# A change to a kernel

A Trainium2 kernel in Tile. Each change is traced through the code before it is run; then its result is given, and at the end why.

## The inputs

The reference program's inputs, by name, type and shape:

~~~text
L0_attn_x: float32 [8, 512, 128]
L0_attn_W_attn: float32 [128, 384]
L0_attn_W_proj: float32 [128, 128]
L0_ffn_router_w: float32 [128, 8]
L0_ffn_w1: float32 [8, 128, 512]
L0_ffn_w2: float32 [8, 512, 128]
L0_c: float32 [8, 128]
L0_wmod: float32 [128, 768]
L1_attn_w_in: float32 [128, 384]
L1_attn_w_gate: float32 [128, 256]
L1_attn_b_gate: float32 [256]
L1_attn_amplitudes: float32 [16, 21]
L1_attn_sharpness: float32 [16, 21]
L1_attn_offsets: float32 [16, 21]
L1_ffn_g1: float32 [128]
L1_ffn_Wq: float32 [128, 128]
L1_ffn_Wdkv: float32 [128, 64]
L1_ffn_Wuk: float32 [64, 128]
L1_ffn_Wuv: float32 [64, 128]
L1_ffn_Wo: float32 [128, 128]
L1_ffn_g2: float32 [128]
L1_ffn_gate_w: float32 [128, 8]
L1_ffn_w1: float32 [8, 128, 256]
L1_ffn_w2: float32 [8, 256, 128]
L1_c: float32 [8, 128]
L1_wmod: float32 [128, 768]
~~~

## The kernel

This version passes the check below. Parts that the changes do not touch are left out, as marked.

~~~python
# ... lines 1 to 4 stand in the diff
from concourse import mybir
from concourse.masks import make_identity
from concourse._compat import with_exitstack
F32 = mybir.dt.float32
F32R = mybir.dt.float32r
BF16 = mybir.dt.bfloat16
I32 = mybir.dt.int32
U32 = mybir.dt.uint32
AF = mybir.ActivationFunctionType
ALU = mybir.AluOpType
AX = mybir.AxisListType
PSUM = bass.MemoryType.PSUM
DRAM = bass.MemoryType.DRAM
B, T, D = 8, 512, 128
P = 128
NB = T // P
HS = 8
NH = 16
NL = 64
NIT = 6
NE0, F0 = 8, 512
NE1, F1 = 8, 256
CAP = B * T // NE0
LAT = 64
NK = 21
class Ring:
    def __init__(self, items):
        self.items, self.n = items, 0
    def next(self):
# ... lines 34 to 41 stand in the diff
    def setup(self, first=0):
        nc, tc, ctx = self.nc, self.tc, self.ctx
        self.cp = cp = ctx.enter_context(tc.tile_pool(name="cp", bufs=1))
        self.dr = dr = ctx.enter_context(tc.tile_pool(name="dr", bufs=1, space=DRAM))
        self.ident = cp.tile([P, P], F32, name="ident")
        make_identity(nc, self.ident)
        self.mhalf = cp.tile([P, NB], F32, name="mhalf")
        nc.gpsimd.memset(self.mhalf, -0.5)
        self.cmask = cp.tile([P, 4], F32, name="cmask")
        nc.vector.tensor_reduce(
            self.cmask,
            self.ident.rearrange("p (r c) -> p c r", c=4),
            AX.X,
            ALU.add,
        )
        self.heads = cp.tile([NH, P], F32, name="heads")
        nc.vector.tensor_reduce(
            self.heads.rearrange("h (g d) -> h g d", d=HS),
            self.ident[:NH, :NH].unsqueeze(2).unsqueeze(3).to_broadcast([NH, NH, HS, 1]),
            AX.X,
            ALU.add,
        )
        self.first = first
        self.xd = [self.A["L0_attn_x"]] + [dr.tile([B, T, D], F32, name=f"x{n}d") for n in range(1, 4)] + [self.out]
    def load_x(self, pool, n, b, tag, bufs=1):
        t = pool.tile([P, NB, D], F32, tag=tag, name=f"{tag}{n}_{b}", bufs=bufs)
# ... lines 68 to 71 left out
    def pmul(self, out, in_, scalar):
        self.nc.gpsimd.tensor_scalar(out, in_, scalar, 0.0, ALU.mult, ALU.add)
    def modulation(self):
        nc, tc, cp = self.nc, self.tc, self.cp
        self.modd = [self.dr.tile([B, 6, D], F32, name=f"modd{l}") for l in range(2)]
        self.modT = cp.tile([P, 2, 2, B], F32, name="modT")
        with tc.tile_pool(name="mods", bufs=1) as sp, tc.tile_pool(name="modp", bufs=2, space=PSUM) as pp:
            for l in range(2):
                crow = sp.tile([B, D], F32, name=f"crow{l}")
# ... lines 81 to 83 left out
                e = sp.tile([B, D], F32, name=f"ce{l}")
                nc.scalar.activation(out=e, in_=crow, func=AF.Exp, scale=-1.0)
                nc.vector.tensor_scalar(e, e, 1.0, None, ALU.add)
                nc.vector.reciprocal(e, e)
                nc.vector.tensor_tensor(e, e, crow, ALU.mult)
                ps = pp.tile([P, 512], F32, tag="m", name=f"mp{l}")
                nc.tensor.transpose(ps[:, :B], e, self.ident[:B, :B])
                scT = sp.tile([P, B], F32, name=f"scT{l}")
                nc.vector.tensor_copy(scT, ps[:, :B])
                row = sp.tile([B, 6, D], F32, name=f"row{l}")
                for h in range(2):
                    pr = pp.tile([P, 512], F32, tag="m", name=f"mr{l}{h}")
                    nc.tensor.matmul(pr[:B, :384], lhsT=scT, rhs=wm[:, 384 * h : 384 * h + 384], start=True, stop=True)
                    nc.vector.tensor_copy(row[:, 3 * h : 3 * h + 3, :], pr[:B, :384].rearrange("p (a b) -> p a b", a=3))
                for j in (1, 4):
                    nc.vector.tensor_scalar(row[:, j, :], row[:, j, :], 1.0, None, ALU.add)
                sg = sp.tile([B, D], F32, name=f"sg{l}")
                ab = sp.tile([B, D], F32, name=f"ab{l}")
# ... lines 102 to 107 left out
                for j in range(2):
                    pt = pp.tile([P, 512], F32, tag="m", name=f"mt{l}{j}")
                    nc.tensor.transpose(pt[:, :B], row[:, j, :], self.ident[:B, :B])
                    nc.vector.tensor_copy(self.modT[:, l, j, :], pt[:, :B])
    def load_mod_bc(self, pool, l, b, j, n=1, bufs=2):
        t = pool.tile([P, n, D], F32, tag=f"mbc{j}", name=f"mbc{l}_{b}_{j}", bufs=bufs)
        self.nc.sync.dma_start(out=t, in_=self.modd[l][b : b + 1, j : j + n, :].to_broadcast([P, n, D]))
        return t
    def norm_stats(self, pool, src, eps, rms, key):
        nc = self.nc
        st = pool.tile([P, NB, 6], F32, tag="st", name=f"st{key}")
        mv = pool.tile([P, NB, 2], F32, tag="mv", name=f"mv{key}")
        for i in range(NB):
            nc.vector.bn_stats(st[:, i, :], src[:, i, :])
            nc.vector.bn_aggr(mv[:, i, :], st[:, i, :])
        r = pool.tile([P, 2, NB], F32, tag="rs", name=f"rs{key}")
        ve = pool.tile([P, NB], F32, tag="ve", name=f"ve{key}")
        if rms:
            nc.gpsimd.tensor_tensor(ve, mv[:, :, 0], mv[:, :, 0], ALU.mult)
            nc.gpsimd.tensor_tensor(ve, ve, mv[:, :, 1], ALU.add)
            nc.gpsimd.tensor_scalar(ve, ve, eps, None, ALU.add)
        else:
            nc.gpsimd.tensor_scalar(ve, mv[:, :, 1], eps, None, ALU.add)
# ... lines 131 to 135 left out
    def normalize(self, pool, src, eps, rms, key, tag="xn", bufs=1):
# ... lines 137 to 139 left out
        for i in range(NB):
            if rms:
                self.pmul(xn[:, i, :], src[:, i, :], r[:, 0, i : i + 1])
            else:
                nc.gpsimd.tensor_scalar(
                    xn[:, i, :], src[:, i, :], r[:, 0, i : i + 1], r[:, 1, i : i + 1], ALU.mult, ALU.add
                )
        return xn
    def transposed(self, pool, bank, xn, scale, bias, key, tag="hT"):
# ... lines 149 to 153 left out
        nc.scalar.activation(out=hT, in_=pt, func=AF.Identity, scale=scale, bias=bias)
        return hT
    def split(self, pool, src, key, tag, scale=1.0, n=T, bufs=1):
# ... lines 157 to 159 left out
        nc.scalar.activation(out=hi, in_=src, func=AF.Copy, scale=scale)
        nc.vector.scalar_tensor_tensor(lo, src, scale, hi.bitcast(F32), ALU.mult, ALU.subtract)
# ... lines 162 to 168 left out
    def l0_attn(self):
        nc, tc = self.nc, self.tc
        with ExitStack() as ctx:
            wp = ctx.enter_context(tc.tile_pool(name="a_w", bufs=1))
            wk = ctx.enter_context(tc.tile_pool(name="a_k", bufs=2))
            w1 = ctx.enter_context(tc.tile_pool(name="a_1", bufs=1))
            psum = ctx.enter_context(tc.tile_pool(name="a_p", bufs=2, space=PSUM))
            dr = ctx.enter_context(tc.tile_pool(name="a_d", bufs=2, space=DRAM))
# ... lines 177 to 197 left out
            def zeros(shape, dt, name, rows=None):
                t = wp.tile(shape, dt, name=name)
# ... lines 200 to 203 left out
            def ring(n, shape, dt, name):
                return Ring([zeros(shape, dt, f"{name}{i}") for i in range(n)])
            q4r = ring(3, [P, 4, T], F32R, "q4")
# ... lines 207 to 212 left out
            for r in k4r.items:
                for s in range(4):
                    nc.sync.dma_start(
                        out=r[96:104, s, :].bitcast(F32).rearrange("p (a l) -> p a l", l=NL),
                        in_=neg[96:104].unsqueeze(1).to_broadcast([8, T // NL, NL]),
# ... lines 218 to 238 left out
            S = [dict() for _ in range(B)]
            def prep(b):
                d = S[b]
# ... lines 242 to 246 left out
                d["q4"], d["k4"] = q4r.next(), k4r.next()
                nc.sync.dma_start(
                    out=d["q4"][96:104].bitcast(F32).rearrange("p s (a x) -> p (s a) x", x=P),
                    in_=zrow.unsqueeze(1).to_broadcast([8, 16, P]),
                )
                for t, (big, nm) in enumerate((("q4", "q"), ("k4", "k"))):
# ... lines 253 to 259 left out
                nc.vector.tensor_reduce(hl, hT.rearrange("p (l w) -> p l w", w=8), AX.X, ALU.add)
                for t, nm in enumerate(("q", "k")):
# ... lines 262 to 266 left out
                    l4 = (ql4r if t == 0 else kl4r).next()
                    f = d[nm + "f"] = wk.tile([P, 4, NL], F32, tag=nm + "f", name=f"{nm}f{b}", bufs=1)
                    nc.scalar.activation(
                        out=f[0:96], in_=pl[0:96, :256].rearrange("p (s l) -> p s l", s=4), func=AF.Copy, scale=0.125
# ... lines 271 to 281 left out
                d["vn"] = vnr.next()
                nc.scalar.copy(d["vn"][:, :, :, 0:16], pv.rearrange("p (j n d) -> p j n d", j=NB, n=8))
                d["klz"] = wk.tile([P, 4, 4, NL], F32R, tag="klz", bufs=3, name=f"klz{b}")
                d["qlz"] = wk.tile([P, 4, 4, NL], F32R, tag="qlz", name=f"qlz{b}", bufs=1)
                d["qlm"] = qlmr.next()
# ... lines 287 to 294 left out
            def mid(b):
                d = S[b]
                M = wk.tile([P, NB, 4, 4], F32, tag="M", name=f"M{b}")
                for i in range(NB):
                    for h in range(2):
                        ps = psF(f"lm{b}{i}{h}")
                        for s in range(2):
                            nc.tensor.matmul(
                                ps[:, 256 * s : 256 * s + 256],
                                lhsT=d["q4"][:, 2 * h + s, i * P : i * P + P],
# ... lines 305 to 308 left out
                        nc.vector.tensor_reduce(
                            M[:, i, 2 * h : 2 * h + 2, :],
                            ps.rearrange("p (s c l) -> p s c l", s=2, c=4),
# ... lines 312 to 316 left out
                for i in range(NB):
                    nc.vector.tensor_copy(ML[:, i, :, 0, :], M[:, i])
                    nc.vector.tensor_tensor(ML[:, i, :, 1, :], M[:, i], ML[:, i, :, 0, :].bitcast(F32), ALU.subtract)
# ... lines 320 to 325 left out
                nc.scalar.copy(MT, pt[0:32, :])
                for s in range(4):
                    nc.sync.dma_start(
                        out=d["q4"][96:104, s, :].bitcast(F32), in_=MT[8 * s : 8 * s + 8, :].bitcast(F32)
# ... lines 330 to 332 left out
                for n in range(8):
                    s, pp = n // 2, n % 2
                    ps = psF(f"nm{b}{n}")
# ... lines 336 to 374 left out
                for n in range(8):
                    nc.scalar.activation(
# ... lines 377 to 379 left out
                        bias=kx[:, 0, n : n + 1],
                        accum_out=kx[:, 1, n : n + 1],
# ... lines 382 to 418 left out
            def second(b):
                d = S[b]
                pn = psB(f"nv{b}")
                for h in range(2):
                    NT = w1.tile([P, NB, 512], F32, tag="NT", name=f"NT{b}{h}")
                    for j in range(NB):
                        ps = psB(f"n{b}{j}{h}")
# ... lines 426 to 464 left out
            def lmap(b):
                d = S[b]
                d["LT"] = []
                for h in range(2):
                    LT = wk.tile([P, 4, T], F32, tag="LT", name=f"LT{b}{h}")
                    for q in range(4):
                        s, pp = 2 * h + q // 2, q % 2
                        ps = psL(f"l{b}{h}{q}")
# ... lines 473 to 489 left out
            def iterate(b, its):
                d = S[b]
                for it in its:
                    last = it == NIT - 1
                    for h in range(2):
# ... lines 495 to 517 left out
                        if not last:
                            nc.scalar.copy(bx[0:64, :, 0:64], Sn[0:64, :, :NL])
                            nc.scalar.copy(bx[64:128, :, 64:128], Sn[64:128, :, :NL])
                        if it == 2:
# ... lines 522 to 525 left out
                            for a in range(2):
                                r, cc = slice(64 * a, 64 * a + 64), slice(64 * a, 64 * a + 64)
                                nc.vector.tensor_tensor(Sn[r, :, :NL], p4[r, :, cc], Sn[r, :, :NL], ALU.add)
                                self.pmul(Sn[r, :, :NL], Sn[r, :, :NL], 0.5)
                                nc.scalar.copy(bx[r, :, cc], Sn[r, :, :NL])
                        d["S"][h] = Sn
                        yield
            def inverse1(b):
                d = S[b]
                yield from self.beside(iterate(b, range(3, NIT)), lmap(b))
                z = zst.next()
                zv = z.rearrange("p n (a d o) -> p n a d o", a=2, o=2)
                for h in range(2):
                    pz = psi(f"p{b}{h}", 1)
                    for n in range(4):
                        nc.tensor.matmul(
                            pz[:, n, 0:8], lhsT=d["bdk"][:, 4 * h + n, :], rhs=d["S"][h][:, n, NL:72], start=True, stop=True
                        )
                    for a in range(2):
                        r = slice(64 * a, 64 * a + 64)
                        nc.vector.tensor_tensor(
                            zv[r, 4 * h : 4 * h + 4, a, :, 0],
                            pz[r, :, 0:8],
                            d["rd"][r, 4 * h : 4 * h + 4].unsqueeze(2).to_broadcast([64, 4, 8]),
# ... lines 550 to 553 left out
            def finish(b):
                d = S[b]
                mb = self.load_mod_bc(wk, 0, b, 2)
                xr = self.load_x(wk, 0, b, "xr")
                num = wk.tile([P, T], F32, tag="num", name=f"num{b}", bufs=1)
                den = dr.tile([NH, T], F32, tag="den", name=f"den{b}")
                for h in range(2):
                    py = psL(f"y{b}{h}")
                    for q in range(4):
                        nc.tensor.matmul(
                            py[32 * q : 32 * q + 32, :],
                            lhsT=d["z"][:, 4 * h + q, :],
                            rhs=d["LT"][h][:, q, :],
                            start=True,
                            stop=True,
                        )
                    ys = wk.tile([P, T], F32, tag="ys", name=f"ys{b}{h}")
                    nc.scalar.copy(ys, py)
                    nc.sync.dma_start(out=num[64 * h : 64 * h + 64, :], in_=ys[0:128:2, :])
                    nc.sync.dma_start(out=den[8 * h : 8 * h + 8, :], in_=ys[1:128:16, :])
                    yield
                yield from self.divide(wk, dr, psL, num, den, b)
                yT = num
                yield
                wg = wk.tile([P, D], F32, tag="wg", name=f"wg{b}")
                nc.vector.tensor_tensor(wg, wpj, mb[:, 0, :], ALU.mult)
                po = psL(f"o{b}")
                for i in range(NB):
                    nc.tensor.matmul(po[:, i * P : i * P + P], lhsT=yT[:, i * P : i * P + P], rhs=wg, start=True, stop=True)
                nc.vector.tensor_tensor(xr, xr, po.rearrange("p (i d) -> p i d", i=NB), ALU.add)
                self.store_x(xr, 1, b)
                yield
            def front(b):
                yield from prep(b)
                yield from mid(b)
            def back(b):
                yield from second(b)
                yield from inverse0(b)
            def last(b):
                yield from inverse1(b)
                yield from finish(b)
            self.pipeline([front, back, last])
    @staticmethod
    def beside(*gens):
        gens = list(gens)
        while gens:
            for g in list(gens):
                try:
                    next(g)
# ... lines 603 to 605 left out
    def l0_ffn(self):
        nc, tc = self.nc, self.tc
        with ExitStack() as ctx:
            wp = ctx.enter_context(tc.tile_pool(name="b_w", bufs=1))
            wk = ctx.enter_context(tc.tile_pool(name="b_k", bufs=2))
            psum = ctx.enter_context(tc.tile_pool(name="b_p", bufs=2, space=PSUM))
            dr = ctx.enter_context(tc.tile_pool(name="b_d", bufs=1, space=DRAM))
# ... lines 613 to 642 left out
            carry = wp.tile([P, B + 1, NE0], F32, name="carry")
            nc.vector.memset(carry[:, 0, :], 0.0)
            slotg = wp.tile([P, B, NB], I32, name="slotg")
            gk = wp.tile([P, B, NB], F32, name="gk")
            def bc8(ap):
                return ap.unsqueeze(2).to_broadcast([P, NB, NE0])
            def route(b):
# ... lines 650 to 652 left out
                bd = lambda j: mb[:, j : j + 1, :].to_broadcast([P, NB, D])
                nc.vector.tensor_tensor(h, xn, bd(1), ALU.mult)
                nc.vector.tensor_tensor(h, h, bd(0), ALU.add)
# ... lines 656 to 667 left out
                nc.scalar.activation(out=q[:, 1], in_=q[:, 0], func=AF.Exp)
                nc.vector.tensor_reduce(t[:, 1, :], q[:, 1], AX.X, ALU.add)
# ... lines 670 to 685 left out
                nc.vector.tensor_tensor(carry[:, b + 1, :], tot, carry[:, b, :], ALU.add)
                nc.vector.tensor_tensor(
                    q[:, 0], pos, carry[:, b : b + 1, :].to_broadcast([P, NB, NE0]), ALU.add
                )
                nc.vector.tensor_tensor(q[:, 0], q[:, 0], oh, ALU.mult)
                nc.vector.tensor_reduce(t[:, 0, :], q[:, 0], AX.X, ALU.add)
                nc.vector.tensor_scalar(t[:, 3, :], t[:, 0, :], float(CAP), None, ALU.is_lt)
                nc.vector.tensor_tensor(gk[:, b, :], t[:, 1, :], t[:, 3, :], ALU.mult)
                nc.vector.tensor_scalar(t[:, 2, :], t[:, 2, :], -float(CAP), float(NE0 * CAP), ALU.mult, ALU.add)
                g = wk.tile([P, 2, NB], F32, tag="rg", name=f"rg{b}")
                nc.vector.scalar_tensor_tensor(g[:, 0, :], t[:, 0, :], float(CAP - 1), t[:, 2, :], ALU.min, ALU.add)
                nc.vector.tensor_copy(slotg[:, b, :], g[:, 0, :])
                nc.vector.tensor_scalar(t[:, 3, :], t[:, 3, :], -float(2 * SL), float(2 * SL), ALU.mult, ALU.add)
                nc.vector.tensor_tensor(g[:, 1, :], g[:, 0, :], t[:, 3, :], ALU.add)
                slots = wk.tile([P, NB], I32, tag="slots", name=f"slots{b}")
                nc.vector.tensor_copy(slots, g[:, 1, :])
                for i in range(NB):
                    nc.gpsimd.indirect_dma_start(
                        out=ebuf,
                        out_offset=bass.IndirectOffsetOnAxis(ap=slots[:, i : i + 1], axis=0),
# ... lines 706 to 711 left out
            for b in range(B):
                for _ in route(b):
                    pass
# ... lines 715 to 736 left out
            for b in range(B):
# ... lines 738 to 750 left out
                nc.vector.tensor_tensor(xr, xr, y, ALU.add)
                self.store_x(xr, 2, b)
    def l1_attn(self):
        nc, tc = self.nc, self.tc
        with ExitStack() as ctx:
            wp = ctx.enter_context(tc.tile_pool(name="c_w", bufs=1))
            wk = ctx.enter_context(tc.tile_pool(name="c_k", bufs=2))
            dr = ctx.enter_context(tc.tile_pool(name="c_d", bufs=2, space=DRAM))
# ... lines 759 to 773 left out
            bias = self.tisa_bias(wp)
            psum = ctx.enter_context(tc.tile_pool(name="c_p", bufs=2, space=PSUM))
            bank = lambda tag, bufs: lambda key: psum.tile([P, 512], F32, tag=tag, name=f"{tag}{key}", bufs=bufs)
            psP, psS, psZ, psA = bank("p", 1), bank("s", 3), bank("z", 3), bank("a", 1)
            st = self.stacks(wp, dr, 4, 4)
            v4r = self.value_ring(wp, 3)
            S = [dict() for _ in range(B)]
            def norm(b):
                S[b]["xn"] = self.normalize(wk, self.load_x(wk, 2, b, "xi"), 1e-5, False, f"c{b}", bufs=2)
                yield
            def prep(b):
                d = S[b]
                xn = d.pop("xn")
                sc, bi = self.modT[:, 1, 1, b : b + 1], self.modT[:, 1, 0, b : b + 1]
                hT = self.transposed(wk, psP, xn, sc, bi, f"c{b}")
                yield
                pr = psP(f"r{b}")
                for i in range(NB):
                    j = NB - 1 - i
                    nc.tensor.matmul(pr[:, j * P : j * P + P], lhsT=xn[:, i, :], rhs=flip, start=True, stop=True)
                hR = wk.tile([P, T], F32, tag="hR", name=f"hR{b}", bufs=1)
                nc.scalar.activation(out=hR, in_=pr, func=AF.Identity, scale=sc, bias=bi)
                yield
                for t, (nm, h) in enumerate((("q", hT), ("k", hR))):
                    pq = psP(f"{nm}{b}")
                    nc.tensor.matmul(pq, lhsT=wqk[t], rhs=h, start=True, stop=True)
                    hi, lo = self.split(wk, pq, f"c{b}", nm, scale=isq if t == 0 else 1.0)
                    d[nm] = self.put_parts(st, nm, (hi, lo, hi) if t == 0 else (hi, hi, lo))
                    yield
                pv = psP(f"v{b}")
                for j in range(NB):
                    nc.tensor.matmul(
                        pv[:, j * P : j * P + P], lhsT=hR[:, j * P : j * P + P], rhs=wnat[:, D : 2 * D], start=True, stop=True
                    )
                d["v4"] = v4r.next()
                nc.scalar.copy(
                    d["v4"].rearrange("p j h (d o) -> p j h d o", o=4)[:, :, :, :, 0],
# ... lines 811 to 878 stand in the diff
                mb = self.load_mod_bc(wk, 1, b, 2)
                oT = d["num"]
                yield from self.divide(wk, dr, psP, oT, d["den"], f"c{b}")
                yield
                hga = wk.tile([P, D], F32, tag="hga", name=f"hga{b}")
                nc.vector.tensor_scalar(hga, mb[:, 0, :], 0.5, None, ALU.mult)
                for h in range(2):
                    pg = psP(f"g{b}{h}")
                    p3 = pg.rearrange("p (i x) -> p i x", i=2)
                    for i in range(2):
                        nc.tensor.matmul(p3[:, i, :], lhsT=one1, rhs=bgate, start=True, stop=False)
                        nc.tensor.matmul(
                            p3[:, i, :], lhsT=oT[:, (2 * h + i) * P : (2 * h + i) * P + P], rhs=wgate, start=False, stop=True
                        )
                    tg = wk.tile([P, 2, D], F32, tag="tg", name=f"tg{b}{h}")
                    nc.scalar.activation(out=tg, in_=p3[:, :, D:], func=AF.Tanh, scale=0.5)
                    nc.vector.scalar_tensor_tensor(tg, tg, 1.0, p3[:, :, :D], ALU.add, ALU.mult)
                    nc.gpsimd.tensor_tensor(tg, tg, hga.unsqueeze(1).to_broadcast([P, 2, D]), ALU.mult)
                    nc.gpsimd.tensor_tensor(xr[:, 2 * h : 2 * h + 2, :], xr[:, 2 * h : 2 * h + 2, :], tg, ALU.add)
# ... lines 898 to 904 stand in the diff
            self.moe_in = [dict() for _ in range(B)]
            dm = ctx.enter_context(self.tc.tile_pool(name="m_d", bufs=1, space=DRAM))
            self.mla(mp, dm)
            self.moe(mp)
    def mla(self, mp, dm):
        nc, tc = self.nc, self.tc
        with ExitStack() as ctx:
            wp = ctx.enter_context(tc.tile_pool(name="d_w", bufs=1))
            wk = ctx.enter_context(tc.tile_pool(name="d_k", bufs=2))
            dr = ctx.enter_context(tc.tile_pool(name="d_d", bufs=2, space=DRAM))
            psum = ctx.enter_context(tc.tile_pool(name="d_p", bufs=2, space=PSUM))
            bank = lambda tag, bufs: lambda key: psum.tile([P, 512], F32, tag=tag, name=f"{tag}{key}", bufs=bufs)
            psP, psS, psZ, psA = bank("p", 1), bank("s", 3), bank("z", 3), bank("a", 1)
            isq = 1.0 / math.sqrt(HS)
            A = self.A
            def load(name, shape, src, eng=nc.sync, pool=wp):
                t = pool.tile(shape, F32, name=name)
                eng.dma_start(out=t, in_=src)
                return t
# ... lines 924 to 942 left out
            st = self.stacks(wp, dr, 4, 4)
            v4r = self.value_ring(wp, 3)
            S = self.moe_in
            def norm(b):
                d = S[b]
                mb = d["mb"] = self.load_mod_bc(wk, 1, b, 3, 3, 5)
                bd = lambda j: mb[:, j : j + 1, :].to_broadcast([P, NB, D])
                xn = self.normalize(wk, self.load_x(wk, 3, b, "xi", 1), 1e-5, False, f"d{b}")
                h = d["h"] = wk.tile([P, NB, D], F32, tag="h", name=f"hd{b}", bufs=5)
                nc.gpsimd.tensor_tensor(h, xn, bd(1), ALU.mult)
                nc.gpsimd.tensor_tensor(h, h, bd(0), ALU.add)
                yield
                d["hn"] = self.normalize(wk, h, 1e-6, True, f"d1{b}", "hn", 2)
                yield
            def prep(b):
                d = S[b]
                hn = d.pop("hn")
                hT = self.transposed(wk, psP, hn, g1, 0.0, f"d{b}")
                yield
                pq = psP(f"q{b}")
                nc.tensor.matmul(pq, lhsT=wq, rhs=hT, start=True, stop=True)
                hi, lo = self.split(wk, pq, f"d{b}", "q", scale=isq)
                d["q"] = self.put_parts(st, "q", (hi, lo, hi))
                yield
                pc = psP(f"c{b}")
                nc.tensor.matmul(pc[:LAT], lhsT=wdkv, rhs=hT, start=True, stop=True)
                cT = wk.tile([LAT, T], F32, tag="cT", name=f"cT{b}")
                nc.scalar.copy(cT, pc[:LAT])
                yield
                pk = psP(f"k{b}")
                nc.tensor.matmul(pk, lhsT=wuk, rhs=cT, start=True, stop=True)
                hi, lo = self.split(wk, pk, f"d{b}", "k")
                d["k"] = self.put_parts(st, "k", (hi, hi, lo))
                yield
                pv = psP(f"v{b}")
                for j in range(NB):
                    nc.tensor.matmul(
                        pv[:, j * P : j * P + P], lhsT=cT[:, j * P : j * P + P], rhs=wuv, start=True, stop=True
                    )
                d["v4"] = v4r.next()
                nc.scalar.copy(
                    d["v4"].rearrange("p j h (d o) -> p j h d o", o=4)[:, :, :, :, 0],
                    pv.rearrange("p (j h d) -> p j h d", j=NB, h=NH),
                )
                yield
            def stack(b, s):
                S[b][s] = self.stack(st, S[b]["q"], S[b]["k"], s)
            def scores(b, s):
                q4, kz = S[b][s]
                M = wk.tile([P, NB, 4], F32, tag="M", name=f"Md{b}{s}")
                for i in range(NB):
                    n = P * (i + 1)
                    g = T // n
                    for c0 in range(0, 4, g):
                        ps = psS(f"{b}{s}{i}{c0}")
                        nc.tensor.matmul(
                            ps[:, : g * n].rearrange("p (c x) -> p c x", c=g),
                            lhsT=q4[:, i * P : i * P + P],
                            rhs=kz[:, c0 : c0 + g, :n],
                            start=True,
                            stop=True,
                        )
                        for c in range(g):
                            junk = wk.tile([P, T], BF16, tag="junk", name=f"jd{b}{s}{i}{c0}{c}", bufs=6)
                            nc.vector.tensor_tensor_reduce(
                                out=junk[:, :n],
                                in0=ps[:, c * n : c * n + n],
                                in1=maskq[:, T - n :],
                                scale=1.0,
                                scalar=-3.0e38,
                                op0=ALU.add,
                                op1=ALU.max,
                                accum_out=M[:, i, c0 + c : c0 + c + 1],
                            )
                        yield
                self.maxima(wk, psP, M, q4, f"d{b}{s}")
                yield
            def weights(b, s):
                d = S[b]
                q4, kz = d.pop(s)
                if s == 0:
                    d["num"] = wk.tile([P, T], F32, tag="num", name=f"numd{b}")
                    d["den"] = dr.tile([NH, T], F32, tag="den", name=f"dend{b}")
                pa = psA(f"{b}{s}")
                Es = []
                for j in range(NB + 2):
                    if j < NB:
                        E = wk.tile([P, 4, T], F32, tag="E", name=f"Ed{b}{s}{j}", bufs=4)
                        Es.append(E)
# ... lines 1032 to 1034 left out
                        for c0 in range(0, 4, g):
                            ps = psZ(f"{b}{s}{j}{c0}")[:, : g * (T - w)].rearrange("p (c x) -> p c x", c=g)
                            for c in range(g):
                                nc.tensor.matmul(
                                    ps[:, c, :], lhsT=kz[:, c0 + c, lo : lo + P], rhs=q4[:, w:], start=True, stop=True
                                )
                            nc.scalar.activation(out=E[:, c0 : c0 + g, lo:], in_=ps[:, :, lo - w :], func=AF.Exp)
                            if c0 == 0 and g == 1:
                                yield
                        nc.gpsimd.affine_select(
                            out=E[:, :, lo : lo + P], in_=E[:, :, lo : lo + P], pattern=[[0, 4], [1, P]],
# ... lines 1046 to 1048 left out
                    if j >= 2:
                        lo = (j - 2) * P
                        for c in range(4):
                            nc.tensor.matmul(
                                pa[32 * c : 32 * c + 32, lo:],
                                lhsT=d["v4"][:, j - 2, 4 * s + c, :],
                                rhs=Es[j - 2][:, c, lo:],
# ... lines 1056 to 1059 left out
                self.gather_heads(wk, pa, d["num"], d["den"], s, f"d{b}{s}")
                yield
            def finish(b):
                d = S[b]
                h, mb, xr = d.pop("h"), d.pop("mb"), self.load_x(wk, 3, b, "xr", 1)
                oT = d["num"]
                yield from self.divide(wk, dr, psP, oT, d["den"], f"d{b}")
                yield
                po = psP(f"w{b}")
                for i in range(NB):
                    nc.tensor.matmul(po[:, i * P : i * P + P], lhsT=oT[:, i * P : i * P + P], rhs=wo, start=True, stop=True)
                nc.vector.tensor_tensor(h, h, po.rearrange("p (i d) -> p i d", i=NB), ALU.add)
                yield
                hn = self.normalize(wk, h, 1e-6, True, f"d2{b}")
                nc.gpsimd.tensor_tensor(h, h, mb[:, 2:3, :].to_broadcast([P, NB, D]), ALU.mult)
                nc.gpsimd.tensor_tensor(xr, xr, h, ALU.add)
# ... lines 1076 to 1079 left out
                pt = psP(f"m{b}")
# ... lines 1081 to 1083 left out
                nc.scalar.activation(out=mT, in_=pt, func=AF.Copy, scale=g2)
# ... lines 1085 to 1087 left out
                pl = psP(f"l{b}")
# ... lines 1089 to 1094 left out
                bc8 = lambda ap: ap.unsqueeze(2).to_broadcast([P, NB, NE1])
                nc.vector.tensor_copy(q[:, 0], pl[:, : NB * NE1].rearrange("p (i e) -> p i e", i=NB))
                for k in range(2):
# ... lines 1098 to 1102 left out
                    if k == 0:
                        nc.vector.scalar_tensor_tensor(q[:, 0], q[:, 1], -1.0e38, q[:, 0], ALU.mult, ALU.add)
                nc.vector.tensor_tensor(t[:, 1, :], t[:, 1, :], t[:, 0, :], ALU.subtract)
                nc.scalar.activation(out=t[:, 1, :], in_=t[:, 1, :], func=AF.Exp)
                nc.vector.tensor_scalar(t[:, 0, :], t[:, 1, :], 1.0, None, ALU.add)
# ... lines 1108 to 1112 left out
                nc.vector.tensor_tensor(comb, q[:, 1], q[:, 2], ALU.add)
                yield
            self.attention_pipeline(norm, prep, stack, scores, weights, finish)
    def moe(self, mp):
        nc, tc = self.nc, self.tc
        with ExitStack() as ctx:
            wp = ctx.enter_context(tc.tile_pool(name="e_w", bufs=1))
# ... lines 1120 to 1124 left out
            nc.scalar.copy(w1[0], self.mw1)
            nc.vector.tensor_tensor(w1[1], self.mw1, w1[0].bitcast(F32), ALU.subtract)
            for b in range(B):
# ... lines 1128 to 1134 left out
                for e in range(NE1):
# ... lines 1136 to 1153 left out
                    for i in range(NB):
# ... lines 1155 to 1157 left out
                        else:
                            nc.vector.scalar_tensor_tensor(acc[:, i, :], pi, cb, acc[:, i, :], ALU.mult, ALU.add)
                nc.gpsimd.tensor_tensor(acc, acc, d["gb"].unsqueeze(1).to_broadcast([P, NB, D]), ALU.mult)
                nc.gpsimd.tensor_tensor(acc, acc, base, ALU.add)
                self.store_x(acc, 4, b)
    def attention_pipeline(self, norm, prep, stack, scores, weights, finish):
        def middle(b):
            for s in range(4):
                g = [scores(b, s)]
                n = 4 * b + s
                if n >= 2:
                    g.append(weights((n - 2) // 4, (n - 2) % 4))
                for k, _ in enumerate(self.beside(*g)):
                    if k == 6 and n + 1 < 4 * B:
                        stack((n + 1) // 4, (n + 1) % 4)
                    yield
        def ends(b):
            if b + 1 < B:
                yield from prep(b + 1)
            if b + 2 < B:
                yield from norm(b + 2)
            if b >= 2:
                yield from finish(b - 2)
        for b in range(2):
            for _ in norm(b):
                pass
        for _ in prep(0):
            pass
        stack(0, 0)
        for b in range(B):
            self.paced(middle(b), ends(b))
        for s in (2, 3):
            for _ in weights(B - 1, s):
                pass
        for b in (B - 2, B - 1):
            for _ in finish(b):
                pass
    def paced(self, main, side):
        n = 0
        done = False
        for _ in main:
# ... lines 1199 to 1204 left out
        for _ in side:
            pass
    def tisa_bias(self, wp):
        nc, tc = self.nc, self.tc
        bias = wp.tile([P, NH, 7 * P], F32, name="tbias")
# ... lines 1210 to 1244 left out
    def stacks(self, wp, dr, nq, nk):
        nc = self.nc
        q = [wp.tile([P, T], F32R, name=f"sq{i}") for i in range(nq)]
        kz = [wp.tile([P, 4, T], F32R, name=f"skz{i}") for i in range(nk)]
# ... lines 1249 to 1265 left out
    def stack(self, st, qd, kd, s):
        nc = self.nc
        q4, kz = st["q"].next(), st["kz"].next()
        nc.sync.dma_start(out=q4.bitcast(F32), in_=qd[4 * s : 4 * s + 4].rearrange("h l d t -> (h l d) t"))
        for c in range(4):
            nc.sync.dma_start(
                out=kz[32 * c : 32 * c + 24, c, :].bitcast(F32), in_=kd[4 * s + c].rearrange("l d t -> (l d) t")
            )
        return q4, kz
    def maxima(self, wk, bank, M, q4, key):
        nc = self.nc
        ML = wk.tile([P, NB, 2, 4], F32R, tag="ML", name=f"ML{key}")
        nc.vector.tensor_copy(ML[:, :, 0, :], M)
        nc.vector.tensor_tensor(ML[:, :, 1, :], M, ML[:, :, 0, :].bitcast(F32), ALU.subtract)
        pt = bank(f"m{key}")
        for i in range(NB):
            nc.tensor.transpose(pt[0:8, i * P : i * P + P], ML[:, i].rearrange("p h c -> p (h c)").bitcast(F32), self.ident)
        MT = wk.tile([8, T], F32R, tag="MT", name=f"MT{key}")
        nc.scalar.copy(MT, pt[0:8, :])
        for l in range(2):
            nc.scalar.dma_start(out=q4[24 + l : P : 32].bitcast(F32), in_=MT[4 * l : 4 * l + 4].bitcast(F32))
# ... lines 1287 to 1295 left out
    def gather_heads(self, wk, pa, num, den, s, key):
        nc = self.nc
        av = wk.tile([P, T], F32, tag="av", name=f"av{key}", bufs=1)
        nc.scalar.copy(av, pa)
        nc.scalar.dma_start(out=num[32 * s : 32 * s + 32, :], in_=av[0:P:4, :])
        nc.scalar.dma_start(out=den[4 * s : 4 * s + 4, :], in_=av[1:P:32, :])
# ... lines 1302 to 1373 left out
~~~

## The check

Each version is built for the chip and then run in the instruction-level simulator with its race detector on. The run must end, and the outputs must be finite and agree with the reference within bounds. A version can fail by a data race, a semaphore race, a deadlock, NaN or inf, wrong values, a read of memory that it has not written, or a refusal by the build. The simulator fills memory that was never written with NaN and refuses most reads of bytes that still belong to an earlier tile. Tile gives a tile its slot at its first write; tiles of one tag take their slots in the order in which the code first writes them, while other ready work may be reordered; a deadlock over slots is found when the kernel is built.

## Change 1, to the kernel above

~~~diff
--- before.py
+++ after.py
@@ -1,4 +1,6 @@
 import math
+from collections import defaultdict
+from itertools import chain
 from contextlib import ExitStack
 import concourse.bass as bass
 import concourse.tile as tile
@@ -34,8 +36,14 @@
         t = self.items[self.n % len(self.items)]
         self.n += 1
         return t
-def bc(ap, shape):
-    return ap.to_broadcast(shape)
+class Slots:
+    def __init__(self):
+        self.due = defaultdict(list)
+    def at(self, slot, fn):
+        self.due[slot].append(fn)
+    def run(self, slot):
+        for fn in self.due.pop(slot, ()):
+            fn()
 class K:
     def __init__(self, ctx, tc, A, out):
         self.ctx, self.tc, self.nc, self.A, self.out = ctx, tc, tc.nc, A, out
@@ -811,68 +819,83 @@
                     pv.rearrange("p (j h d) -> p j h d", j=NB, h=NH),
                 )
                 yield
-            def stack(b, s):
-                S[b][s] = self.stack(st, S[b]["q"], S[b]["k"], s)
-            def scores(b, s):
-                q4, kz = S[b][s]
-                M = wk.tile([P, NB, 4], F32, tag="M", name=f"Mc{b}{s}")
-                for i in range(NB):
-                    for c in range(4):
-                        ps = psS(f"{b}{s}{i}{c}")
-                        nc.tensor.matmul(
-                            ps, lhsT=q4[:, i * P : i * P + P], rhs=kz[:, c, :], start=True, stop=True
-                        )
-                        sb = wk.tile([P, T], BF16, tag="sb", name=f"sb{b}{s}{i}{c}", bufs=4)
-                        nc.vector.tensor_tensor_reduce(
-                            out=sb,
-                            in0=ps,
-                            in1=bias[:, 4 * s + c, i * P : i * P + T],
-                            scale=1.0,
-                            scalar=-3.0e38,
-                            op0=ALU.add,
-                            op1=ALU.max,
-                            accum_out=M[:, i, c : c + 1],
-                        )
-                        if c % 2:
-                            yield
-                self.maxima(wk, psP, M, q4, f"c{b}{s}")
-                yield
-            def weights(b, s):
-                d = S[b]
-                q4, kz = d.pop(s)
+            slots = Slots()
+            NT = 16
+            N = 4 * B
+            def score(n, t):
+                b, s = divmod(n, 4)
+                i, c = divmod(t, 4)
+                d = S[b]
+                if t == 0:
+                    d["M", s] = wk.tile([P, NB, 4], F32, tag="M", name=f"Mc{n}")
+                q4, kz = d[s]
+                ps = psS(f"{n}_{t}")
+                nc.tensor.matmul(ps, lhsT=q4[:, i * P : i * P + P], rhs=kz[:, c, :], start=True, stop=True)
+                def consume():
+                    junk = wk.tile([P, T], BF16, tag="sb", name=f"sb{n}_{t}", bufs=4)
+                    nc.vector.tensor_tensor_reduce(
+                        out=junk,
+                        in0=ps,
+                        in1=bias[:, 4 * s + c, i * P : i * P + T],
+                        scale=1.0,
+                        scalar=-3.0e38,
+                        op0=ALU.add,
+                        op1=ALU.max,
+                        accum_out=d["M", s][:, i, c : c + 1],
+                    )
+                slots.at(NT * n + t + 1, consume)
+            def weight(n, t):
+                b, s = divmod(n, 4)
+                j, c = divmod(t, 4)
+                d = S[b]
+                q4, kz = d[s]
+                g = NT * (n + 2) + t
+                if c == 0:
+                    d["E", s, j] = wk.tile([P, 4, T], F32, tag="E", name=f"E{n}_{j}", bufs=4)
+                E = d["E", s, j]
+                ps = psZ(f"{n}_{t}")
+                nc.tensor.matmul(ps, lhsT=kz[:, c, j * P : j * P + P], rhs=q4, start=True, stop=True)
+                bj = bias[:, 4 * s + c, j * P : j * P + T]
+                if t in POOLED:
+                    slots.at(g + 1, lambda: nc.scalar.copy(E[:, c, :], ps))
+                    slots.at(g + 2, lambda: nc.gpsimd.tensor_tensor(E[:, c, :], E[:, c, :], bj, ALU.add))
+                else:
+                    slots.at(g + 1, lambda: nc.vector.tensor_tensor(E[:, c, :], ps, bj, ALU.add))
+                if c % 2:
+                    e = E[:, c - 1 : c + 1, :]
+                    slots.at(g + 3, lambda: nc.scalar.activation(out=e, in_=e, func=AF.Exp))
+                if c == 3:
+                    slots.at(g + 5, lambda: average(n, j))
+            def average(n, j):
+                b, s = divmod(n, 4)
+                d = S[b]
+                if j == 0:
+                    d["pa"] = psA(f"{n}")
+                E = d.pop(("E", s, j))
+                pa = d["pa"]
+                for c in range(4):
+                    nc.tensor.matmul(
+                        pa[32 * c : 32 * c + 32, :],
+                        lhsT=d["v4"][:, j, 4 * s + c, :],
+                        rhs=E[:, c, :],
+                        start=(j == 0),
+                        stop=(j == NB - 1),
+                    )
+            def gather(n):
+                b, s = divmod(n, 4)
+                d = S[b]
                 if s == 0:
                     d["num"] = wk.tile([P, T], F32, tag="num", name=f"numc{b}")
                     d["den"] = dr.tile([NH, T], F32, tag="den", name=f"denc{b}")
-                pa = psA(f"{b}{s}")
-                Es = []
-                for j in range(NB + 1):
-                    if j < NB:
-                        E = wk.tile([P, 4, T], F32, tag="E", name=f"E{b}{s}{j}", bufs=4)
-                        Es.append(E)
-                        for c in range(4):
-                            ps = psZ(f"{b}{s}{j}{c}")
-                            nc.tensor.matmul(ps, lhsT=kz[:, c, j * P : j * P + P], rhs=q4, start=True, stop=True)
-                            bj = bias[:, 4 * s + c, j * P : j * P + T]
-                            if c < 3:
-                                nc.scalar.copy(E[:, c, :], ps)
-                                nc.gpsimd.tensor_tensor(E[:, c, :], E[:, c, :], bj, ALU.add)
-                            else:
-                                nc.vector.tensor_tensor(E[:, c, :], ps, bj, ALU.add)
-                            if c % 2:
-                                nc.scalar.activation(out=E[:, c - 1 : c + 1, :], in_=E[:, c - 1 : c + 1, :], func=AF.Exp)
-                                yield
-                    if j:
-                        for c in range(4):
-                            nc.tensor.matmul(
-                                pa[32 * c : 32 * c + 32, :],
-                                lhsT=d["v4"][:, j - 1, 4 * s + c, :],
-                                rhs=Es[j - 1][:, c, :],
-                                start=(j == 1),
-                                stop=(j == NB),
-                            )
-                        yield
-                self.gather_heads(wk, pa, d["num"], d["den"], s, f"c{b}{s}")
-                yield
+                self.gather_heads(wk, d["pa"], d["num"], d["den"], s, f"c{n}")
+            def stack(n):
+                b, s = divmod(n, 4)
+                S[b][s] = self.stack(st, S[b]["q"], S[b]["k"], s)
+            def top(n):
+                b, s = divmod(n, 4)
+                self.maxima(wk, psP, S[b].pop(("M", s)), S[b][s][0], f"c{n}")
+            SIDE = 3
+            POOLED = {1, 3, 5, 6, 7, 9, 11, 13, 14, 15}
             def finish(b):
                 d = S[b]
                 xr = self.load_x(wk, 2, b, "xr", 1)
@@ -898,7 +921,39 @@
                     yield
                 self.store_x(xr, 3, b)
                 yield
-            self.attention_pipeline(norm, prep, stack, scores, weights, finish)
+            def ends(b):
+                if b + 1 < B:
+                    yield from prep(b + 1)
+                if b + 2 < B:
+                    yield from norm(b + 2)
+            for b in range(2):
+                for _ in norm(b):
+                    pass
+            for _ in prep(0):
+                pass
+            stack(0)
+            side = iter(())
+            for g in range(NT * (N + 3)):
+                n, t = divmod(g, NT)
+                if t == 0 and n % 4 == 1:
+                    side = chain(side, ends(n // 4))
+                if t == 9 and n >= 6 and n % 4 == 2:
+                    side = chain(side, finish(n // 4 - 1))
+                if t == 6 and n + 1 < N:
+                    stack(n + 1)
+                if t == 2 and 1 <= n <= N:
+                    top(n - 1)
+                if t == 7 and n >= 3:
+                    gather(n - 3)
+                if n < N:
+                    score(n, t)
+                if 2 <= n < N + 2:
+                    weight(n - 2, t)
+                slots.run(g)
+                if g % SIDE == 0:
+                    next(side, None)
+            for _ in side:
+                pass
     def l1_ffn(self):
         with ExitStack() as ctx:
             mp = ctx.enter_context(self.tc.tile_pool(name="m_w", bufs=1))
~~~

### Trace

1. The hunks in order.
- Imports of `defaultdict` and `chain` are added.
- The module function `bc` is removed and a host-side class `Slots` added.
- In `l1_attn`, the generators `scores` and `weights` become `score`, `weight`, `average`, `gather` and `top`, and `stack(b, s)` becomes `stack(n)`. They touch, among others, PSUM tags `s`(3), `z`(3), `a`(1), `p`(1), SBUF tags `M`, `sb`(4), `E`(4), `num`, and DRAM tag `den`.
- `attention_pipeline` is replaced here by a slot loop over `g` in 0..559 with a `side` chain. `mla` still uses `attention_pipeline`.

2. Does any name vanish? No printed line calls `bc(`; the printed broadcasts use `.to_broadcast` or the local `bc8`. Left-out lines could call it, and nothing printed decides that. The inner `stack(n)` hides nothing, since it calls `self.stack`. `NT` and `N` are local.

3. Do the closures bind the right values? Each `consume` and each lambda is made inside one call of `score` or `weight`, so `ps`, `E`, `c`, `bj`, `e`, `n` and `j` belong to that call. `weight(n - 2, t)` is called at `g = 16n + t`, and inside it `g = NT * (n + 2) + t` gives the same number. Every callback is due at a later slot, and `slots.run(g)` comes after the adds. The last one is `weight(31, 15)` at 543, with `average` at 548, below 560. No callback is lost.

4. Scores through PSUM tag `s`. At g=0 the matmul writes tile 0; at g=1 tile 1 is written, then tile 0 is consumed; at g=3 tile 3 needs the slot of tile 0, whose reader stands earlier, at g=1. Middle trip n=5, t=7: written at 87, consumed at 88. The last, n=31, t=15, is written at 511 and consumed at 512. At most two tiles are pending against three slots.

5. Is M complete before its reader? `score(n,15)` is consumed at 16(n+1), and `top(n)` runs at 16(n+1)+2, two slots later. `M(n+1)` is first written at 16(n+1)+1, before `top(n)` has read `M(n)`, so two are alive. The tag has `bufs=2` from `a`-style pool `c_k`, and `M(n-1)` was read at 16n+2. `M(n+1)` therefore takes a slot whose reader is already in the code. `S[b].pop(("M", s))` matches the key `d["M", s]`, and the last `consume` has used it by then.

6. The q4 and kz rings have four items. `stack(n+1)` comes at t=6 of n and takes item (n+1)%4, last held by n-3. The weights of n-3 run at slots 16(n-1)..16(n-1)+15, so all their matmuls come earlier in the code. `top(n)` writes rows 24 and 25 of each 32-row block at 16(n+1)+2: after the last score matmul of n at 16n+15 and before its first weight matmul at 16(n+2). These are ordinary tile accesses that the framework orders. `d[s]` is no longer popped, which leaves a host reference only.

7. E, for n=0 (base 32). t=0 is not in `POOLED`: VectorE writes E[:,0] at 33. t=1 is pooled: ScalarE copies at 34, GpSimd adds at 35. The exp for c=0,1 is due at 33+3=36, after both. t=2: vector at 35; t=3: copy at 36, add at 37, exp at 38. Average at 35+5=40, after that exp. At t=5,6,7: adds at 39, 40, 41 in relative order copy-then-add, and the exps at 40 and 42. For j=1, c=0 is t=4 (vector at 37) and c=1's add is at 32+5+2=39, before the exp at 40. For t=13,14,15: add of 13 at 47, exp at 48; adds of 14 and 15 at 48 and 49, exp at 50. No exp precedes an add of its pair.

8. Could E or `z` run out of slots in a cycle? E(n,j) is first written at base+4j+1 and last read at base+4j+8. The fourth E after it is first written at base+4j+17. Every release precedes the new first write in the code. A `z` tile is read at the slot after its matmul, so three slots suffice. GpSimd touches only E and bias, both SBUF; ScalarE and VectorE read the PSUM. The Trainium skill's PSUM page bars GpSimd from PSUM, and this obeys it.

9. The single `a` bank. `average(n,0)` runs at 16(n+2)+8 and `average(n,3)` at 16(n+3)+4. `gather(n)` is at t=7 of n+3, and the next `average(n+1,0)` is at t=8 of n+3. The copy out stands one slot before the next tile's first write, so `d["pa"]` is replaced only after use. Four groups with `start=(j == 0)` are open together, but at `32 * c`, one quadrant each; by the PSUM page a first matmul clears bits in its bank × quadrant only, so none clears another.

10. Does prep deliver q and k before `stack`? For b=1, `ends(0)` is chained at g=16; nexts fall at 18, 21, 24, 27, 30. k is put at the fourth (27), v4 at the fifth (30), and `norm(2)` at 33. `stack(4)` comes at n=3, t=6, g=54. In a middle block, `finish(b)` is chained at n=4b+6, t=9, and `ends(b+2)` follows at n=4b+9. From the former to `stack(4(b+3))` at n=4b+11, t=6 are 77 slots, about 25 nexts. `finish` prints four yields of its own plus those of `divide` (left out), and four nexts of prep are needed, so `divide` could take about 17.

11. Finish and its inputs. `gather(4b+3)` is at n=4b+6, t=7; `finish(b)` is chained at t=9. For b=7 that is n=34, t=7 and t=9, and the final `for _ in side` drains it. n=33 chains `ends(8)`, whose two conditions are false. num(b+2) first appears at n=4b+11, against a `finish(b)` started at 4b+6; two buffers hold.

12. v4 with three items: prep(b+3) writes from n=4b+9, while the last average of batch b is at slot t=4 of n=4b+6. Closed. The single `p` bank is shared by `top` and the side work; each printed `psP` user is emptied before its yield. Whether `divide` holds a bank across a yield is left out.

13. Weighing. Data values and operands match the earlier arithmetic; the choice of engine for each bias add changes only. No slot, key or order was found broken. The riskiest new access is `average(n+1, 0)` into the only `a` bank, closed by `if t == 7 and n >= 3:` running one slot ahead. Residual risk sits in left-out lines: a use of `bc`, and the yields in `divide`. The forecast is a pass.

Verdict before the run: it passes the check (chance of passing: 86 in 100).

### Result

The version passed the check.

## Why change 1 passed

A near version produced NaN or inf:

~~~text
NonfiniteError: denc0_7944 has 2048 nan elements, 25%
~~~

From that version to this one:

~~~diff
--- before.py
+++ after.py
@@ -927,6 +927,4 @@
                 if b + 2 < B:
                     yield from norm(b + 2)
-                if b >= 1:
-                    yield from finish(b - 1)
             for b in range(2):
                 for _ in norm(b):
@@ -938,6 +936,8 @@
             for g in range(NT * (N + 3)):
                 n, t = divmod(g, NT)
-                if t == 12 and n % 4 == 0 and n // 4 < B + 1:
+                if t == 0 and n % 4 == 1:
                     side = chain(side, ends(n // 4))
+                if t == 9 and n >= 6 and n % 4 == 2:
+                    side = chain(side, finish(n // 4 - 1))
                 if t == 6 and n + 1 < N:
                     stack(n + 1)
~~~

The easiest break is host order between `gather` and `finish`. `gather(n - 3)` writes four rows of `den` per group, and a batch needs four groups. Group 4b+3 is gathered at n=4b+6, t=7. The passing version queues `finish` with `if t == 9 and n >= 6 and n % 4 == 2:`, two slots later, so every row of `num` and `den` is written in the code before `divide` can read it.

The near version instead ended `ends(b)` with `finish(b - 1)` and queued it at t=12 of n=4b. For b=1 that is g=76. Advances fall at 78, 81, 84, 87 and 90 for `prep`, 93 for `norm`, and 96 for the first step of `finish(0)`. `gather(2)` ran at 87, but `gather(3)` comes only at 103. Three of four groups were present, so 4 × 512 = 2048 of the 16 × 512 = 8192 elements of `denc0` were unwritten. That is the message's count and its 25%. The deciding rule comes from the code and the check: a read traced before its write depends on no write, and never-written memory holds NaN. The read inside `divide` is left out, but the name and count match.

On a chip. No chip run of this version is shown, and a pass in the simulator leaves that open.

The trace in hindsight. Step 11 decided it: it placed "`gather(4b+3)` is at n=4b+6, t=7" before the queueing of `finish(b)` at t=9, and recounting confirms both, along with n=34 for b=7. Steps 2, 10 and 12 rested on left-out lines: a possible use of `bc`, the number of yields in `divide` (room for about 17), and whether `divide` holds the `p` bank across a yield. The pass shows that none of the three broke this version in the simulator.

To carry over. When generators are replaced by a slot timetable, compute for each consumer the earliest slot at which it can be advanced and compare it with the slot of the last producer call for the same buffer, counting all parts of that buffer.
